# A change to a kernel

A Trainium2 kernel in Tile for eight cores. Each change is traced through the code before it is run; then its result is given, and at the end why.

## The inputs

From the reference program:

~~~python
kernel_name = 'mk_flamingo_gated_d1_seqx_r8_892359'
~~~

The reference program's inputs, by name, type and shape, before any split over the cores:

~~~text
x: bfloat16 [4, 256, 256]
ctx_512: bfloat16 [4, 256, 64]
g_xattn: bfloat16 [1]
g_ffn: bfloat16 [1]
L0_xattn_W: bfloat16 [1, 128]
L0_xattn_b: bfloat16 [1]
L0_ffn_w_router: bfloat16 [256, 32]
L0_ffn_corr_bias: bfloat16 [32]
L0_ffn_gate_w: bfloat16 [32, 256, 176]
L0_ffn_up_w: bfloat16 [32, 256, 176]
L0_ffn_down_w: bfloat16 [32, 176, 256]
L0_ffn_sh_gate_w: bfloat16 [256, 352]
L0_ffn_sh_up_w: bfloat16 [256, 352]
L0_ffn_sh_down_w: bfloat16 [352, 256]
~~~

## The kernel

This version passes the check below.

~~~python
import concourse.bass as bass
import concourse.tile as tile
from concourse import mybir
from concourse.libnrt import get_dma_mask_from_physical, logical_to_physical_core_id, PhysicalAddress
from concourse.masks import make_identity
ACT = mybir.ActivationFunctionType
ALU = mybir.AluOpType
AX = mybir.AxisListType
F32 = mybir.dt.float32
BF = mybir.dt.bfloat16
ET = mybir.EngineType
P = 128
H = 256
M = 176
NE = 32
TOK = 256
NCH = 11
BIG = 1.0e30
SPINS = (9, 2, 2, 1, 2, 1)
def input_shard_spec():
    tq = ("core_a", "core_b")
    return {
        "x": (tq, None, None),
        "ctx_512": (tq, None, None),
        "L0_ffn_gate_w": ("hbm", None, None),
        "L0_ffn_up_w": ("hbm", None, None),
        "L0_ffn_down_w": ("hbm", None, None),
        "L0_ffn_sh_gate_w": (None, "hbm"),
        "L0_ffn_sh_up_w": (None, "hbm"),
        "L0_ffn_sh_down_w": ("hbm", None),
    }
def sender_mask(arm, rank):
    base = arm.logical - arm.logical % 8
    dst = logical_to_physical_core_id(base, arm.node_id_4)
    return get_dma_mask_from_physical(logical_to_physical_core_id(base + rank, arm.node_id_4), dst)
def kernel(tc, ins, outs):
    nc = tc.nc
    out = outs[0]
    x_d = ins["x"]
    ctx_d = ins["ctx_512"]
    from contextlib import ExitStack
    with ExitStack() as es:
        cst = es.enter_context(tc.sbuf_pool(name="cst", bufs=1))
        wts = es.enter_context(tc.sbuf_pool(name="wts", bufs=1))
        act = es.enter_context(tc.sbuf_pool(name="act", bufs=1))
        wk = es.enter_context(tc.sbuf_pool(name="wk", bufs=5))
        ps = es.enter_context(tc.psum_pool(name="ps", bufs=7))
        pj = es.enter_context(tc.psum_pool(name="pj", bufs=1))
        e16 = nc.vector.snap((nc.vector.partition_id() % 2) * 16)
        f16 = nc.vector.snap(16 - e16)
        es.enter_context(tc.manual_schedule(engines={ET.PE, ET.Activation, ET.DVE, ET.Pool, ET.SP}))
        def bank(dt=F32, name="mm"):
            return ps.tile([P, 2, TOK], dt, name=name, tag="mm")
        identb = cst.tile([P, P], BF, name="identb")
        make_identity(nc, identb[:])
        x_sb = act.tile([P, 2, H], BF, name="x_sb")
        nc.sync.dma_start(out=x_sb[:], in_=x_d[0].rearrange("(t p) h -> p t h", p=P))
        ctx_sb = act.tile([P, 2, 64], BF, name="ctx_sb")
        nc.scalar.dma_start(out=ctx_sb[:], in_=ctx_d[0].rearrange("(t p) d -> p t d", p=P))
        gb = cst.tile([P, 3], BF, name="gb")
        for i, n in enumerate(("g_xattn", "g_ffn")):
            nc.gpsimd.dma_start(out=gb[:, i:i + 1], in_=ins[n][:].partition_broadcast(P))
        wcol = cst.tile([64, 2], BF, name="wcol")
        nc.sync.dma_start(out=wcol[:], in_=ins["L0_xattn_W"][:].rearrange("o (c p) -> p (o c)", p=64))
        nc.scalar.dma_start(out=gb[:, 2:3], in_=ins["L0_xattn_b"][:].partition_broadcast(P))
        cb_bias = cst.tile([P, NE], BF, name="cb_bias")
        wr = cst.tile([P, 2, NE], BF, name="wr")
        nc.gpsimd.dma_start(out=wr[:], in_=ins["L0_ffn_w_router"][:].rearrange("(p j) e -> p j e", j=2))
        nc.gpsimd.dma_start(out=cb_bias[:], in_=ins["L0_ffn_corr_bias"][:].partition_broadcast(P))
        shg = wts.tile([P, 2, M], BF, name="shg")
        nc.sync.dma_start(out=shg[:], in_=ins["L0_ffn_sh_gate_w"][:].rearrange("(p j) m -> p j m", j=2))
        shu = wts.tile([P, 2, M], BF, name="shu")
        nc.sync.dma_start(out=shu[:], in_=ins["L0_ffn_sh_up_w"][:].rearrange("(p j) m -> p j m", j=2))
        shc = wts.tile([P, 2, P], BF, name="shc")
        raw = {}
        wgt = {}
        for g in range(2):
            for nm, key in (("g", "L0_ffn_gate_w"), ("u", "L0_ffn_up_w")):
                wgt[nm, g] = wts.tile([P, 2, 8, M], BF, name=f"w{nm}{g}")
                src = ins[key][8 * g:8 * g + 8]
                if (nm, g) == ("u", 1):
                    for j in range(2):
                        nc.sync.dma_start(out=wgt[nm, g][:, j], in_=src.rearrange("e (p j) m -> j p e m", j=2)[j])
                else:
                    raw[nm, g] = wts.tile([P, 8, 2, M], BF, name=f"r{nm}{g}")
                    nc.sync.dma_start(out=raw[nm, g][:], in_=src.rearrange("e (p j) m -> p e j m", j=2))
        wd = []
        for g in range(2):
            c = wts.tile([P, NCH, H], BF, name=f"wd{g}")
            nc.sync.dma_start(out=c[:], in_=ins["L0_ffn_down_w"][8 * g:8 * g + 8].rearrange("e (q c) h -> (e q) c h", c=NCH))
            wd.append(c)
        shd = wts.tile([P, 2, H], BF, name="shd")
        nc.sync.dma_start(out=shd[:, 0, :], in_=ins["L0_ffn_sh_down_w"][0:P])
        nc.sync.dma_start(out=shd[:M - P, 1, :], in_=ins["L0_ffn_sh_down_w"][P:M])
        def reorder(copy, nm, g, j):
            copy(wgt[nm, g][:, j], raw[nm, g][:, :, j, :])
        warm = cst.tile([P, 1], F32, name="warm")
        nc.vector.memset(warm[:], 0.0)
        nc.scalar.activation(warm[:], warm[:], ACT.Silu)
        nhalf = cst.tile([P, 2], F32, name="nhalf")
        nc.vector.memset(nhalf[:], -0.5)
        onesb = cst.tile([P, TOK], BF, name="onesb")
        nc.vector.memset(onesb[:], -1.0 / 32.0)
        dyn = cst.tile([P, NE], F32, name="dyn")
        rv = [act.tile([P, 8, H], BF, name=f"rv{t}") for t in range(2)]
        recv = [r[:, 1:8, :] for r in rv]
        nc.vector.memset(recv[0], 0.0)
        nc.vector.memset(shc[:], 0.0)
        nc.vector.memset(dyn[:, bass.ds(e16, 1)], 0.0)
        nc.vector.memset(dyn[:, bass.ds(f16, 1)], 0.0)
        ident = cst.tile([P, P], F32, name="ident")
        nc.vector.tensor_copy(ident[:], identb[:])
        junk = pj.tile([P, TOK], F32, name="junk")
        def spin(n):
            for _ in range(n):
                nc.tensor.matmul(junk[:], onesb[:, 0:P], onesb[:], start=True, stop=True)
        spin(SPINS[0])
        tg = cst.tile([P, 2], F32, name="tg")
        nc.scalar.activation(tg[:], gb[:, 0:2], ACT.Tanh)
        pc = ps.tile([64, TOK], BF, name="pc", tag="mm")
        for t in range(2):
            nc.tensor.transpose(pc[:, t * P:(t + 1) * P], ctx_sb[:, t, :], identb[:])
        spin(SPINS[1])
        ctxT = act.tile([64, TOK], BF, name="ctxT")
        st1 = act.tile([P, 2, 6], F32, name="st1")
        mv1 = act.tile([P, 2, 2], F32, name="mv1")
        rs1 = act.tile([P, 2], F32, name="rs1")
        for t in range(2):
            nc.vector.bn_stats(st1[:, t, :], x_sb[:, t, :])
        for t in range(2):
            nc.vector.bn_aggr(mv1[:, t, :], st1[:, t, :])
        ve = act.tile([P, 2], F32, name="ve")
        nc.vector.tensor_scalar(ve[:, 0:1], mv1[:, 0, 1:2], 1e-5, None, ALU.add)
        nc.vector.tensor_copy(ctxT[:], pc[:])
        nc.vector.tensor_scalar(ve[:, 1:2], mv1[:, 1, 1:2], 1e-5, None, ALU.add)
        for t in range(2):
            nc.gpsimd.tensor_tensor(rs1[:, t:t + 1], ve[:, t:t + 1], nhalf[:, 0:1], ALU.pow)
        hb = cst.tile([P, 1], F32, name="hb")
        nc.vector.tensor_scalar(hb[:], gb[:, 2:3], 0.5, None, ALU.mult)
        tg4 = cst.tile([P, 1], F32, name="tg4")
        nc.vector.tensor_scalar(tg4[:], tg[:, 0:1], 0.4, None, ALU.mult)
        k03 = cst.tile([P, 1], F32, name="k03")
        nc.vector.tensor_scalar(k03[:], tg[:, 0:1], 0.3, None, ALU.mult)
        pi = ps.tile([P, 2], F32, name="pi", tag="mm")
        for t in range(2):
            nc.tensor.matmul(pi[:, t:t + 1], ctxT[:, t * P:(t + 1) * P], wcol[:, 0:1], start=True, stop=True)
        pz = ps.tile([P, TOK], F32, name="pz", tag="mm")
        nc.tensor.matmul(pz[:], wcol[:, 1:2].to_broadcast([64, P]), ctxT[:], start=True, stop=True)
        sb = act.tile([P, 2], F32, name="sb")
        s1 = act.tile([P, 2], F32, name="s1")
        y = act.tile([P, 2, H], F32, name="y")
        nc.vector.tensor_scalar(s1[:, 0:1], rs1[:, 0:1], tg4[:, 0:1], 1.0, ALU.mult, ALU.add)
        nc.vector.tensor_scalar(sb[:], pi[:], 0.5, hb[:, 0:1], ALU.mult, ALU.add)
        nc.vector.tensor_scalar(y[:, 0, :], x_sb[:, 0, :], s1[:, 0:1], None, ALU.mult)
        th = act.tile([P, 2, TOK], F32, name="th")
        sth = act.tile([P, 2], F32, name="sth")
        for t in range(2):
            nc.scalar.activation(th[:, t, :], pz[:], ACT.Tanh, bias=sb[:, t:t + 1], scale=0.5, accum_out=sth[:, t:t + 1])
        pm = ps.tile([P, NE], F32, name="pm", tag="mm")
        for j in range(2):
            nc.tensor.matmul(pm[:], onesb[:, 0:P], wr[:, j, :], start=(j == 0), stop=(j == 1))
        spin(SPINS[2])
        mx = act.tile([P, 2], F32, name="mx")
        z = act.tile([P, 2, H + 1], F32, name="z")
        nmean = act.tile([P, 2], F32, name="nmean")
        nk3 = cst.tile([P, 1], F32, name="nk3")
        nc.vector.tensor_scalar(nk3[:], tg[:, 0:1], -0.3 / H, None, ALU.mult)
        nc.vector.tensor_scalar(s1[:, 1:2], rs1[:, 1:2], tg4[:, 0:1], 1.0, ALU.mult, ALU.add)
        for t in range(2):
            nc.gpsimd.tensor_tensor(mx[:, t:t + 1], mv1[:, t, 0:1], s1[:, t:t + 1], ALU.mult)
            nc.gpsimd.tensor_scalar(nmean[:, t:t + 1], sth[:, t:t + 1], nk3[:, 0:1], mx[:, t:t + 1], ALU.mult, ALU.subtract)
            nc.gpsimd.tensor_scalar(z[:, t, H:H + 1], nmean[:, t:t + 1], -1.0, (1e-5 * H) ** 0.5, ALU.mult, ALU.add)
        nc.vector.scalar_tensor_tensor(z[:, 0, 0:H], th[:, 0, :], k03[:, 0:1], y[:, 0, :], ALU.mult, ALU.add)
        nc.vector.tensor_scalar(y[:, 1, :], x_sb[:, 1, :], s1[:, 1:2], None, ALU.mult)
        tf16 = cst.tile([P, 1], F32, name="tf16")
        nc.vector.tensor_scalar(tf16[:], tg[:, 1:2], 16.0, None, ALU.mult)
        nc.vector.scalar_tensor_tensor(z[:, 1, 0:H], th[:, 1, :], k03[:, 0:1], y[:, 1, :], ALU.mult, ALU.add)
        sq = act.tile([P, 2, H + 1], F32, name="sq")
        ssq = act.tile([P, 2], F32, name="ssq")
        ptf = [ps.tile([P, 2, P], F32, name=f"ptf{t}", tag="mm") for t in range(2)]
        for t in range(2):
            nc.scalar.activation(sq[:, t, :], z[:, t, :], ACT.Square, bias=nmean[:, t:t + 1], accum_out=ssq[:, t:t + 1])
            v = z[:, t, 0:H].rearrange("p (h j) -> p j h", j=2)
            for j in range(2):
                nc.tensor.transpose(ptf[t][:, j, :], v[:, j, :], ident[:])
            spin(SPINS[3 + t])
        wrc = cst.tile([P, 2, NE], F32, name="wrc")
        for d, o16 in ((0, e16), (16, f16)):
            nc.vector.scalar_tensor_tensor(wrc[:, :, d:d + 16], wr[:, :, bass.ds(o16, 16)], 8.0,
                                           pm[:, bass.ds(o16, 16)].unsqueeze(1).to_broadcast([P, 2, 16]), ALU.mult, ALU.add)
        rs2 = act.tile([P, 2], F32, name="rs2")
        xTf = act.tile([P, 2, 2, P], F32, name="xTf")
        for t in range(2):
            nc.gpsimd.tensor_tensor(rs2[:, t:t + 1], ssq[:, t:t + 1], nhalf[:, 0:1], ALU.pow)
            if t == 0:
                for w, o in ((shg, 0), (shu, 64)):
                    nc.gpsimd.tensor_copy(shc[:, :, o:o + M - P], w[:, :, P:M])
            (nc.vector.tensor_copy if t == 0 else nc.scalar.copy)(xTf[:, t], ptf[t][:])
        reorder(nc.gpsimd.tensor_copy, "g", 0, 0)
        def logits(t):
            for j in range(2):
                nc.tensor.matmul(pl[:, t, :], xTf[:, t, j, :], wrc[:, j, :], start=(j == 0), stop=(j == 1))
        xfb = act.tile([P, 2, H], BF, name="xfb")
        pt = [ps.tile([P, 2, P], BF, name=f"pt{t}", tag="mm") for t in range(2)]
        xT = act.tile([P, 2, TOK], BF, name="xT")
        for t in range(2):
            nc.vector.tensor_scalar(xfb[:, t, :], z[:, t, 0:H], nmean[:, t:t + 1], rs2[:, t:t + 1], ALU.add, ALU.mult)
            v = xfb[:, t, :].rearrange("p (h j) -> p j h", j=2)
            for j in range(2):
                nc.tensor.transpose(pt[t][:, j, :], v[:, j, :], identb[:])
            if t == 0:
                spin(SPINS[5])
        nc.scalar.copy(xT[:, :, 0:P], pt[0][:])
        reorder(nc.vector.tensor_copy, "g", 0, 1)
        nc.vector.tensor_copy(xT[:, :, P:TOK], pt[1][:])
        reorder(nc.vector.tensor_copy, "u", 0, 0)
        reorder(nc.vector.tensor_copy, "u", 0, 1)
        m1 = act.tile([P, 2], F32, name="m1")
        ntg = cst.tile([P, 1], F32, name="ntg")
        nc.vector.tensor_tensor(m1[:], mv1[:, :, 0], rs1[:], ALU.mult)
        nc.vector.tensor_scalar(ntg[:], tg[:, 0:1], -0.4, None, ALU.mult)
        s2 = act.tile([P, 2], F32, name="s2")
        nc.vector.tensor_scalar(s2[:], m1[:], ntg[:, 0:1], k03[:, 0:1], ALU.mult, ALU.add)
        sc = act.tile([P, 2, NE], F32, name="sc")
        nc.gpsimd.memset(recv[1], 0.0)
        cc = es.enter_context(tc.collective(replica_groups=[list(range(8))], shared_outs=[recv[0], recv[1]], sems=3))
        xhalf = act.tile([P, 2, H], F32, name="xhalf")
        for t in range(2):
            nc.gpsimd.tensor_scalar(xhalf[:, t, :], z[:, t, 0:H], s2[:, t:t + 1], 0.5, ALU.add, ALU.mult)
        hT = act.tile([P, 24, TOK], BF, name="hT")
        cb = act.tile([P, 2, TOK], BF, name="cb")
        def gw(k, j, nm):
            return wgt[nm, k // 11][:, j].rearrange("p e m -> p (e m)")[:, (k % 11)::11]
        st = {}
        def mm(q, nm):
            pp = bank(F32, "p" + nm)
            for i in range(2):
                for j in range(2):
                    nc.tensor.matmul(pp[:, i, :], gw(2 * q + i, j, nm), xT[:, j, :], start=(j == 0), stop=(j == 1))
            st[nm, q] = pp
        def silu(q):
            st["s", q] = wk.tile([P, 2, TOK], BF, name="s")
            nc.scalar.activation(st["s", q][:], st["g", q][:], ACT.Silu, scale=16.0)
        def gates(q):
            mm(q, "g")
            silu(q)
        def ups(q):
            mm(q, "u")
        def prod(q):
            u = wk.tile([P, 2, TOK], BF, name="u", bufs=8)
            nc.vector.tensor_tensor(u[:], st["u", q][:], st["s", q][:], ALU.mult)
            st["h", q] = u
        def prod_shared():
            n = M - P
            nc.vector.tensor_tensor(hT[:, 22, :], st["u", 11][:], st["s", 11][:, 0, :], ALU.mult)
            nc.vector.tensor_tensor(hT[:n, 23, :], st["g", 11][64:64 + n, 1, :], st["s", 11][:n, 1, :], ALU.mult)
        def comb_mul(q, eng):
            if q == 5:
                cbv = cb[:]
            else:
                cbv = cb[:, (2 * q) // 11:(2 * q) // 11 + 1, :].to_broadcast([P, 2, TOK])
            eng.tensor_tensor(hT[:, 2 * q:2 * q + 2, :], st["h", q][:], cbv, ALU.mult)
        cb5 = cst.tile([P, NE], F32, name="cb5")
        sfc = act.tile([P, 2, NE], F32, name="sfc")
        pr = act.tile([P, 16, 6], F32, name="pr")
        gs = act.tile([P, 16], F32, name="gs")
        g8 = act.tile([P, 2, 8], F32, name="g8")
        pen = act.tile([P, 16], F32, name="pen")
        sg = act.tile([P, 2, NE], F32, name="sg")
        msk = act.tile([P, 2, NE], F32, name="msk")
        m8 = act.tile([P, 2, 8], F32, name="m8")
        comb = act.tile([P, 2, 16], F32, name="comb")
        cl = act.tile([P, 2, 16, 16], BF, name="cl")
        def first(t):
            tt = slice(t * P, (t + 1) * P)
            for dst, w in ((pg11[:, 0, tt], shg), (pg11[:, 1, tt], shc), (pu11[:, tt], shu)):
                for j in range(2):
                    nc.tensor.matmul(dst, w[:, j, 0:P], xT[:, j, tt], start=(j == 0), stop=(j == 1))
        pg11 = bank(F32, "pg")
        pu11 = ps.tile([P, TOK], F32, name="pu11", tag="mm")
        st["g", 11], st["u", 11] = pg11, pu11
        first(0)
        first(1)
        silu(11)
        gates(0)
        pl = ps.tile([P, 2, NE], F32, name="pl", tag="mm")
        for t in range(2):
            logits(t)
            nc.scalar.activation(sc[:, t, :], pl[:, t, :], ACT.Tanh, scale=rs2[:, t:t + 1])
        prod_shared()
        ups(0)
        gates(1)
        for d, o16 in ((0, e16), (16, f16)):
            nc.vector.tensor_scalar(cb5[:, d:d + 16], cb_bias[:, bass.ds(o16, 16)], 0.5, None, ALU.add)
        nc.vector.tensor_scalar(sg[:], sc[:], 0.5, 0.5, ALU.mult, ALU.add)
        nc.vector.scalar_tensor_tensor(sfc[:], sc[:], 0.5, cb5[:].unsqueeze(1).to_broadcast([P, 2, NE]), ALU.mult, ALU.add)
        s4 = sfc[:].rearrange("p t (g k) -> p (t g) k", k=4)
        prod(0)
        nc.vector.tensor_tensor(pr[:, :, 0:3], s4[:, :, 0:3], s4[:, :, 1:4], ALU.add)
        nc.vector.tensor_tensor(pr[:, :, 3:5], s4[:, :, 0:2], s4[:, :, 2:4], ALU.add)
        nc.vector.tensor_tensor(pr[:, :, 5:6], s4[:, :, 0:1], s4[:, :, 3:4], ALU.add)
        nc.vector.tensor_reduce(gs[:], pr[:], AX.X, ALU.max)
        for t in range(2):
            nc.vector.max(g8[:, t, :], gs[:, 8 * t:8 * t + 8])
        for t in range(2):
            nc.vector.tensor_scalar(pen[:, 8 * t:8 * t + 8], gs[:, 8 * t:8 * t + 8], g8[:, t, 3:4], -BIG, ALU.is_lt, ALU.mult)
        reorder(nc.gpsimd.tensor_copy, "g", 1, 0)
        reorder(nc.gpsimd.tensor_copy, "g", 1, 1)
        ups(1)
        prod(1)
        nc.vector.tensor_tensor(msk[:].rearrange("p t (g k) -> p (t g) k", k=4), s4, pen[:].unsqueeze(2).to_broadcast([P, 16, 4]), ALU.add)
        for t in range(2):
            nc.vector.max(m8[:, t, :], msk[:, t, :])
        for t in range(2):
            nc.vector.scalar_tensor_tensor(comb[:, t, :], msk[:, t, 0:16], m8[:, t, 5:6], sg[:, t, 0:16], ALU.is_ge, ALU.mult)
        gates(2)
        ups(2)
        prod(2)
        nc.vector.tensor_copy(cl[:], comb[:].unsqueeze(3).to_broadcast([P, 2, 16, 16]))
        gates(3)
        ups(3)
        prod(3)
        gates(4)
        pcb = bank(F32, "pcb")
        for g in range(2):
            for t in range(2):
                nc.tensor.matmul(pcb[:, g, t * P:(t + 1) * P], cl[:, t, 8 * g:8 * g + 8, :].rearrange("p a b -> p (a b)"), identb[:], start=True, stop=True)
        nc.scalar.copy(cb[:], pcb[:])
        ups(4)
        prod(4)
        todo = [1, 3, 5, 7, 9]
        for q in (0, 2, 4):
            comb_mul(q, nc.gpsimd)
        for q in range(5, 11):
            gates(q)
            ups(q)
            prod(q)
            if q in (6, 8):
                comb_mul(q, nc.gpsimd)
            while todo and todo[0] < q:
                comb_mul(todo.pop(0), nc.vector)
                if q < 10:
                    break
        comb_mul(10, nc.vector)
        ORDER = [22, 23] + list(range(22))
        part = [r[:, 0, :] for r in rv]
        def down(t, c0, c1):
            acc = ps.tile([P, c1 - c0], F32, name=f"acc{t}_{c0}", tag="mm")
            for i, k in enumerate(ORDER):
                if k < 22:
                    lhsT, rhs = hT[:, k, t * P:(t + 1) * P], wd[k // 11][:, k % 11, c0:c1]
                else:
                    n = P if k == 22 else M - P
                    lhsT, rhs = hT[:n, k, t * P:(t + 1) * P], shd[:n, k - 22, c0:c1]
                nc.tensor.matmul(acc[:], lhsT, rhs, start=(i == 0), stop=(i == 23))
            nc.vector.scalar_tensor_tensor(part[t][:, c0:c1], acc[:], tf16[:, 0:1], xhalf[:, t, c0:c1], ALU.mult, ALU.add)
        def exchange(first, pieces):
            for arm in tc.SwitchCoreId([ET.Pool], n=256):
                rank = arm.logical % 8
                if rank == 0 and first == 0:
                    cc.wait_entry_barrier(synchronizes=[])
                for i, (t, c0, c1) in enumerate(pieces, first):
                    if rank != 0:
                        dst_phys = logical_to_physical_core_id(arm.logical - rank, arm.node_id_4)
                        dpa = PhysicalAddress.from_phys(dst_phys, node_id=arm.node_id_4)
                        cc.remote_dma(rv[t][:, rank, c0:c1], part[t][:, c0:c1], remote_sem=cc.sems[i], pid=dpa.pnc,
                                      routing_id=dpa.rid, dma_engine_mask=sender_mask(arm, rank))
                    else:
                        tot = sum(bin(sender_mask(arm, r)).count("1") for r in range(1, 8))
                        cc.wait_inc(cc.sems[i], tot, acquire=[rv[t][:, 1:8, c0:c1]])
        o = [act.tile([P, 4, H], BF, name=f"o{t}") for t in range(2)]
        def finish(t, c0, c1):
            nc.vector.tensor_tensor(o[t][:, :, c0:c1], rv[t][:, 0:8:2, c0:c1], rv[t][:, 1:8:2, c0:c1], ALU.add)
        def store(t, c0, c1):
            with tc.If(pid_sp == 0):
                nc.sync.dma_start(out=out[:, t * P:(t + 1) * P, c0:c1].rearrange("b p h -> p b h"), in_=o[t][:, :, c0:c1])
        C = 176
        pid_sp = nc.sync.partition_id()
        down(0, 0, H)
        exchange(0, [(0, 0, H)])
        finish(0, 0, H)
        store(0, 0, H)
        down(1, 0, C)
        down(1, C, H)
        exchange(1, [(1, 0, C), (1, C, H)])
        finish(1, 0, C)
        finish(1, C, H)
        store(1, 0, H)
~~~

## The check

Each version is built for the chip and then run in the instruction-level simulator with its race detector on. The run must end, and the outputs must be finite and agree with the reference within bounds. A version can fail by a data race, a semaphore race, a deadlock, NaN or inf, wrong values, a read of memory that it has not written, or a refusal by the build. The simulator fills memory that was never written with NaN and refuses most reads of bytes that still belong to an earlier tile. Tile gives a tile its slot at its first write; tiles of one tag take their slots in the order in which the code first writes them, while other ready work may be reordered; a deadlock over slots is found when the kernel is built.

## Change 1, to the kernel above

~~~diff
--- before.py
+++ after.py
@@ -16,7 +16,7 @@
 TOK = 256
 NCH = 11
 BIG = 1.0e30
-SPINS = (9, 2, 2, 1, 2, 1)
+SPINS = (9, 2, 5, 1, 2, 3)
 def input_shard_spec():
     tq = ("core_a", "core_b")
     return {
@@ -72,6 +72,10 @@
         shu = wts.tile([P, 2, M], BF, name="shu")
         nc.sync.dma_start(out=shu[:], in_=ins["L0_ffn_sh_up_w"][:].rearrange("(p j) m -> p j m", j=2))
         shc = wts.tile([P, 2, P], BF, name="shc")
+        hT = act.tile([P, 24, TOK], BF, name="hT")
+        nc.gpsimd.memset(hT[:, 23, :], 0.0)
+        shd = wts.tile([P, 2, H], BF, name="shd")
+        nc.gpsimd.memset(shd[:, 1, :], 0.0)
         raw = {}
         wgt = {}
         for g in range(2):
@@ -89,7 +93,6 @@
             c = wts.tile([P, NCH, H], BF, name=f"wd{g}")
             nc.sync.dma_start(out=c[:], in_=ins["L0_ffn_down_w"][8 * g:8 * g + 8].rearrange("e (q c) h -> (e q) c h", c=NCH))
             wd.append(c)
-        shd = wts.tile([P, 2, H], BF, name="shd")
         nc.sync.dma_start(out=shd[:, 0, :], in_=ins["L0_ffn_sh_down_w"][0:P])
         nc.sync.dma_start(out=shd[:M - P, 1, :], in_=ins["L0_ffn_sh_down_w"][P:M])
         def reorder(copy, nm, g, j):
@@ -104,7 +107,7 @@
         dyn = cst.tile([P, NE], F32, name="dyn")
         rv = [act.tile([P, 8, H], BF, name=f"rv{t}") for t in range(2)]
         recv = [r[:, 1:8, :] for r in rv]
-        nc.vector.memset(recv[0], 0.0)
+        nc.vector.memset(recv[0].bitcast(F32), 0.0)
         nc.vector.memset(shc[:], 0.0)
         nc.vector.memset(dyn[:, bass.ds(e16, 1)], 0.0)
         nc.vector.memset(dyn[:, bass.ds(f16, 1)], 0.0)
@@ -125,16 +128,15 @@
         st1 = act.tile([P, 2, 6], F32, name="st1")
         mv1 = act.tile([P, 2, 2], F32, name="mv1")
         rs1 = act.tile([P, 2], F32, name="rs1")
-        for t in range(2):
+        ve = act.tile([P, 2], F32, name="ve")
+        def var(t):
             nc.vector.bn_stats(st1[:, t, :], x_sb[:, t, :])
-        for t in range(2):
             nc.vector.bn_aggr(mv1[:, t, :], st1[:, t, :])
-        ve = act.tile([P, 2], F32, name="ve")
-        nc.vector.tensor_scalar(ve[:, 0:1], mv1[:, 0, 1:2], 1e-5, None, ALU.add)
+            nc.vector.tensor_scalar(ve[:, t:t + 1], mv1[:, t, 1:2], 1e-5, None, ALU.add)
+            nc.gpsimd.tensor_tensor(rs1[:, t:t + 1], ve[:, t:t + 1], nhalf[:, 0:1], ALU.pow)
+        var(0)
         nc.vector.tensor_copy(ctxT[:], pc[:])
-        nc.vector.tensor_scalar(ve[:, 1:2], mv1[:, 1, 1:2], 1e-5, None, ALU.add)
-        for t in range(2):
-            nc.gpsimd.tensor_tensor(rs1[:, t:t + 1], ve[:, t:t + 1], nhalf[:, 0:1], ALU.pow)
+        var(1)
         hb = cst.tile([P, 1], F32, name="hb")
         nc.vector.tensor_scalar(hb[:], gb[:, 2:3], 0.5, None, ALU.mult)
         tg4 = cst.tile([P, 1], F32, name="tg4")
@@ -149,8 +151,8 @@
         sb = act.tile([P, 2], F32, name="sb")
         s1 = act.tile([P, 2], F32, name="s1")
         y = act.tile([P, 2, H], F32, name="y")
+        nc.vector.tensor_scalar(sb[:], pi[:], 0.5, hb[:, 0:1], ALU.mult, ALU.add)
         nc.vector.tensor_scalar(s1[:, 0:1], rs1[:, 0:1], tg4[:, 0:1], 1.0, ALU.mult, ALU.add)
-        nc.vector.tensor_scalar(sb[:], pi[:], 0.5, hb[:, 0:1], ALU.mult, ALU.add)
         nc.vector.tensor_scalar(y[:, 0, :], x_sb[:, 0, :], s1[:, 0:1], None, ALU.mult)
         th = act.tile([P, 2, TOK], F32, name="th")
         sth = act.tile([P, 2], F32, name="sth")
@@ -170,6 +172,8 @@
             nc.gpsimd.tensor_tensor(mx[:, t:t + 1], mv1[:, t, 0:1], s1[:, t:t + 1], ALU.mult)
             nc.gpsimd.tensor_scalar(nmean[:, t:t + 1], sth[:, t:t + 1], nk3[:, 0:1], mx[:, t:t + 1], ALU.mult, ALU.subtract)
             nc.gpsimd.tensor_scalar(z[:, t, H:H + 1], nmean[:, t:t + 1], -1.0, (1e-5 * H) ** 0.5, ALU.mult, ALU.add)
+        for w, o in ((shg, 0), (shu, 64)):
+            nc.vector.tensor_copy(shc[:, :, o:o + M - P], w[:, :, P:M])
         nc.vector.scalar_tensor_tensor(z[:, 0, 0:H], th[:, 0, :], k03[:, 0:1], y[:, 0, :], ALU.mult, ALU.add)
         nc.vector.tensor_scalar(y[:, 1, :], x_sb[:, 1, :], s1[:, 1:2], None, ALU.mult)
         tf16 = cst.tile([P, 1], F32, name="tf16")
@@ -192,9 +196,6 @@
         xTf = act.tile([P, 2, 2, P], F32, name="xTf")
         for t in range(2):
             nc.gpsimd.tensor_tensor(rs2[:, t:t + 1], ssq[:, t:t + 1], nhalf[:, 0:1], ALU.pow)
-            if t == 0:
-                for w, o in ((shg, 0), (shu, 64)):
-                    nc.gpsimd.tensor_copy(shc[:, :, o:o + M - P], w[:, :, P:M])
             (nc.vector.tensor_copy if t == 0 else nc.scalar.copy)(xTf[:, t], ptf[t][:])
         reorder(nc.gpsimd.tensor_copy, "g", 0, 0)
         def logits(t):
@@ -222,12 +223,11 @@
         s2 = act.tile([P, 2], F32, name="s2")
         nc.vector.tensor_scalar(s2[:], m1[:], ntg[:, 0:1], k03[:, 0:1], ALU.mult, ALU.add)
         sc = act.tile([P, 2, NE], F32, name="sc")
-        nc.gpsimd.memset(recv[1], 0.0)
+        nc.gpsimd.memset(recv[1].bitcast(F32), 0.0)
         cc = es.enter_context(tc.collective(replica_groups=[list(range(8))], shared_outs=[recv[0], recv[1]], sems=3))
         xhalf = act.tile([P, 2, H], F32, name="xhalf")
         for t in range(2):
             nc.gpsimd.tensor_scalar(xhalf[:, t, :], z[:, t, 0:H], s2[:, t:t + 1], 0.5, ALU.add, ALU.mult)
-        hT = act.tile([P, 24, TOK], BF, name="hT")
         cb = act.tile([P, 2, TOK], BF, name="cb")
         def gw(k, j, nm):
             return wgt[nm, k // 11][:, j].rearrange("p e m -> p (e m)")[:, (k % 11)::11]
@@ -286,6 +286,7 @@
         pl = ps.tile([P, 2, NE], F32, name="pl", tag="mm")
         for t in range(2):
             logits(t)
+        for t in range(2):
             nc.scalar.activation(sc[:, t, :], pl[:, t, :], ACT.Tanh, scale=rs2[:, t:t + 1])
         prod_shared()
         ups(0)
@@ -350,8 +351,7 @@
                 if k < 22:
                     lhsT, rhs = hT[:, k, t * P:(t + 1) * P], wd[k // 11][:, k % 11, c0:c1]
                 else:
-                    n = P if k == 22 else M - P
-                    lhsT, rhs = hT[:n, k, t * P:(t + 1) * P], shd[:n, k - 22, c0:c1]
+                    lhsT, rhs = hT[:, k, t * P:(t + 1) * P], shd[:, k - 22, c0:c1]
                 nc.tensor.matmul(acc[:], lhsT, rhs, start=(i == 0), stop=(i == 23))
             nc.vector.scalar_tensor_tensor(part[t][:, c0:c1], acc[:], tf16[:, 0:1], xhalf[:, t, c0:c1], ALU.mult, ALU.add)
         def exchange(first, pieces):
~~~

### Trace

1. The diff, hunk by hunk.
 - `SPINS`: entry 2 goes 2→5, entry 5 goes 1→3; more matmuls into `junk` (pool `pj`).
 - `hT` and `shd` are created earlier; two Pool memsets are added, on `hT[:, 23, :]` and `shd[:, 1, :]`; the later declarations are removed.
 - `recv[0]` (DVE) and `recv[1]` (Pool) are zeroed through `.bitcast(F32)`.
 - The statistics are regrouped in `var(t)`; `sb` and `s1[:, 0:1]` swap places on DVE.
 - The `shc` copies from `shg`/`shu` move from Pool to DVE.
 - Both `logits(t)` are issued before the two Tanh activations on `sc`.
 - In `down`, chunk k=23 contracts over 128 partitions instead of 48.

2. `spin` writes only `junk[:]`, the single `pj` tile of 256 fp32 (1 KiB), with `start=True, stop=True`. Its operands are `onesb`, written by `nc.vector.memset(onesb[:], -1.0 / 32.0)`. Could extra spins interrupt an accumulation? `spin(SPINS[2])` follows the two `pm` matmuls, the second with stop. `spin(SPINS[5])` follows two finished transposes into `pt[0]`. By the Trainium skill's PSUM page `first_mm` clears bits in its own bank only, and `junk` has a bank of its own beside the seven of `ps`. No other engine reads `junk`. Only time changes.

3. The new zeroing and k=23. The old form used `hT[:48, 23]` and `shd[:48, 1]`. The new one reads all 128 partitions.
 - `hT[:, 23, :]`: Pool memset over 128 partitions, then `prod_shared` on DVE writes `hT[:n, 23, :]` with n = 176−128 = 48. Partitions 48..127 keep 0.0.
 - `shd[:, 1, :]`: Pool memset, then `nc.sync.dma_start(out=shd[:M - P, 1, :], ...)` fills partitions 0..47; 48..127 stay 0.0.
 - k=22: `shd[:, 0, :]` gets 128 rows from `[0:P]`, and `hT[:, 22, :]` is written on all partitions. k−22 gives 0 and 1, both in range.
 The extra 80 rows therefore contribute 0·0, finite, and the sum is unchanged.
 Is each overwrite ordered after its memset? Both pass through the same tile objects, so write-after-write edges arise from Pool to SP's DMA and from Pool to DVE; Tile makes these semaphores. No later line makes a second `hT` or `shd`, since both old declarations are deleted.

4. Can SP's wait on the Pool memset close a cycle? Pool's queue before it holds `make_identity`'s share, the DMA issues for `gb`, `wr` and `cb_bias`, then the memsets. None of them waits on weights from SP. SP's `shd` DMA comes after the other weight loads, whose destinations are fresh. The queue order is acyclic. Both are SBUF targets, so Pool's lack of a PSUM port does not matter. Space: the same tiles, `bufs=1`, moved only; no growth.

5. The bitcast. `rv[t]` is `[P, 8, 256]` in bf16, and `recv` is `r[:, 1:8, :]`: byte offset 512, 7·256·2 = 3584 contiguous bytes per partition. As fp32 this is `[P, 7, 128]`, 7·128·4 = 3584 bytes, start divisible by 4. 0.0 has the same bits in both dtypes. Does it cover everything `finish` later reads? `rv[t][:, 0:8:2]` and `rv[t][:, 1:8:2]` touch slots 0 to 7; slot 0 is `part[t]`, written by `down`, and slots 1..7 are zeroed, then filled by the remote DMAs. The same bytes of the same tile are touched, so `shared_outs` still follows both memsets: `recv[0]` far earlier, `recv[1]` on the line before `cc`. The bitcast method's own code is not printed; the view it needs has an even unit-stride last dimension, so a halved last dimension is the natural outcome.

6. `var(t)`. Trip 0: `bn_stats` on `x_sb[:, 0]`, `bn_aggr` to `mv1[:, 0]`, `ve[:, 0:1]`, and Pool's pow to `rs1[:, 0:1]`. Then the `ctxT` copy, then trip 1 on column 1. `st1`, `mv1`, `rs1` and `ve` exist before the function; `nhalf` is memset earlier. DVE's short back-to-back dependent ops need real waits, as the Vector engine page warns that DRAIN does not protect a same-engine read; these go through ordinary tile accesses, so Tile's dependency tracking sees them. `ctxT` waits for `pc`, whose transposes need only `ctx_sb` and `identb`. Trip 1 after it does not feed PE's transposes. No cycle.

7. The swap. `sb` reads `pi` and `hb`; `hb` is written above. `pi` comes from PE with `ctxT` (already earlier in DVE's order) and `wcol`. `s1[:, 0:1]` needs `rs1` from Pool, which depends on trip 0 only. Neither needs the other. DVE's `sb` is the only reader of `pi`, and frees its slot earlier than before.

8. `shc`. DVE order: `memset(shc)`, much later the copies to columns 0:48 and 64:112 from `w[:, :, 128:176]`. Both sources come from SP loads early in SP's queue, before the first `raw` load and before the `shd` DMA, so DVE waits on nothing that waits on DVE. The reader is `first(t)` on PE, far later in code. Remaining columns 48:64 and 112:128 stay zero, so `silu(11)` over all partitions remains defined. Pool loses two copies between its `rs2[:, 0:1]` and `rs2[:, 1:2]`; no one relied on those as an ordering.

9. `logits`. `pl` is one bank: 2·32·4 = 256 bytes. Group t=0: j=0 start, j=1 stop. Group t=1: start clears the bank's bits, not its data, and t=0 never accumulates again, so `pl[:, 0, :]` survives. ACT's two Tanh reads now follow both groups, with PE's writes and ACT's reads of this bank still ordered by Tile's bank tracking. Does ACT's order feed back? `silu(11)`, `silu(0)`, then the two Tanh, as before; PE's `logits(1)` loses a wait on ACT.

10. Slots of tag `mm`, seven: pc 0, pi 1, pz 2, pm 3, ptf0 4, ptf1 5, pt0 6, pt1 0, pg11 1, pu11 2, pg(0) 3, pl 4, pu(0) 5, pg(1) 6. First writes keep this order. Releases needed: pt1 needs the `ctxT` copy; pg11 needs `sb`; pu11 needs both `th`; pg(0) needs `wrc`; pl needs `xTf[:, 0]`; pu(0) needs `xTf[:, 1]`; pg(1) needs the `xT[:, :, 0:P]` copy. All stand before their successors' DVE and ACT consumers. pu(3) takes pl's slot 4 after pu(1) 0, pg(2) 1, pu(2) 2, pg(3) 3; the Tanh pair precedes `silu(1)` on ACT. No cycle.

11. Weighing. Every hunk traced keeps values and order. The riskiest new access is PE's full read of `hT[:, 23]` and `shd[:, 1]`, closed by the two Pool memsets preceding the partial writes. The residual doubt is the bitcast of a slice, a build matter, with shape and alignment in its favour. The forecast is a pass.

Verdict before the run: it passes the check (chance of passing: 90 in 100).

### Result

The version passed the check.

## Why change 1 passed

A near version read memory that it had not written, or went out of bounds:

~~~text
concourse.bass_interp.WorkerFailure: Worker process crashed during simulation: 1 (exit code 1), 2 (exit code 1), 3 (exit code 1), 4 (exit code 1), 5 (exit code 1), 6 (exit code 1), 7 (exit code 1), 8 (exit code 1)
Worker 1 raised RuntimeError: Attempt to read data for sbuf tensor shd_158 (id: 26) accessed memory that's potentially conflicting with
- shd_140 (line 75, id: 16)
(The other workers' errors are in this exception's `raised`, and on stderr.)
~~~

From that version to this one:

~~~diff
--- before.py
+++ after.py
@@ -73,4 +73,6 @@
         nc.sync.dma_start(out=shu[:], in_=ins["L0_ffn_sh_up_w"][:].rearrange("(p j) m -> p j m", j=2))
         shc = wts.tile([P, 2, P], BF, name="shc")
+        hT = act.tile([P, 24, TOK], BF, name="hT")
+        nc.gpsimd.memset(hT[:, 23, :], 0.0)
         shd = wts.tile([P, 2, H], BF, name="shd")
         nc.gpsimd.memset(shd[:, 1, :], 0.0)
@@ -92,5 +94,4 @@
             nc.sync.dma_start(out=c[:], in_=ins["L0_ffn_down_w"][8 * g:8 * g + 8].rearrange("e (q c) h -> (e q) c h", c=NCH))
             wd.append(c)
-        shd = wts.tile([P, 2, H], BF, name="shd")
         nc.sync.dma_start(out=shd[:, 0, :], in_=ins["L0_ffn_sh_down_w"][0:P])
         nc.sync.dma_start(out=shd[:M - P, 1, :], in_=ins["L0_ffn_sh_down_w"][P:M])
@@ -107,5 +108,5 @@
         rv = [act.tile([P, 8, H], BF, name=f"rv{t}") for t in range(2)]
         recv = [r[:, 1:8, :] for r in rv]
-        nc.vector.memset(recv[0][:, :, 0:2], 0.0)
+        nc.vector.memset(recv[0].bitcast(F32), 0.0)
         nc.vector.memset(shc[:], 0.0)
         nc.vector.memset(dyn[:, bass.ds(e16, 1)], 0.0)
@@ -223,11 +224,9 @@
         nc.vector.tensor_scalar(s2[:], m1[:], ntg[:, 0:1], k03[:, 0:1], ALU.mult, ALU.add)
         sc = act.tile([P, 2, NE], F32, name="sc")
-        nc.gpsimd.memset(recv[1][:, :, 0:2], 0.0)
+        nc.gpsimd.memset(recv[1].bitcast(F32), 0.0)
         cc = es.enter_context(tc.collective(replica_groups=[list(range(8))], shared_outs=[recv[0], recv[1]], sems=3))
         xhalf = act.tile([P, 2, H], F32, name="xhalf")
         for t in range(2):
             nc.gpsimd.tensor_scalar(xhalf[:, t, :], z[:, t, 0:H], s2[:, t:t + 1], 0.5, ALU.add, ALU.mult)
-        hT = act.tile([P, 24, TOK], BF, name="hT")
-        nc.gpsimd.memset(hT[:, 23, :], 0.0)
         cb = act.tile([P, 2, TOK], BF, name="cb")
         def gw(k, j, nm):
~~~

The easiest place to break was the widened k=23 read in `down`, `shd[:, k - 22, c0:c1]` with `hT[:, k, ...]`. The DMA `shd[:M - P, 1, :]` fills only 48 partitions of that chunk and `prod_shared` fills 48 of `hT[:, 23, :]`, so the other 80 must come from memsets of the very tiles that are read.

In this version they do. `shd` is created once, `nc.gpsimd.memset(shd[:, 1, :], 0.0)` covers it, and the DMAs and matmuls use that same tile. `hT` is likewise created once, before its memset, so the extra rows add 0·0.

The near version kept a second `shd = wts.tile([P, 2, H], BF, name="shd")` after the memset. The pool has `bufs=1` and a tile's default tag is its name, so both used one slot. The DMAs and matmuls then used the new tile, whose partitions 48 to 127 of chunk 1 had only been written under the old one. The message says this: reading `shd_158` touched memory potentially conflicting with `shd_140`. The reading instruction is not named; it is likely the k=23 matmul. The check's stated rule decides: most reads of bytes that still belong to an earlier tile are refused. Deleting the second declaration removes the cause.

On a chip. No chip run of this version is shown, and a pass in the simulator leaves that open.

The trace in hindsight. The forecast was right. Step 3 decided it with "No later line makes a second `hT` or `shd`", whose `shd` half is what the near version breaks (it too made `hT` only once, and it zeroed only two columns of each `recv` slot, which the message does not concern); the closing step credits only the memsets, which the near version had too. Step 5 is false where it says slots 1..7 are "then filled by the remote DMAs": every send targets rank 0, so on ranks 1 to 7 those slots keep their zeros, and `finish` reads them there. Step 5's bitcast shape was a guess, since the method is not printed; the build's acceptance and the pass settle it for this kernel. Step 10's slot numbers rest on an assumed rotation of the seven slots; the pass shows only that no deadlock was found. Step 6's "does not feed PE's transposes" holds for those into `pc`, but not for all: trip 1 feeds those into `ptf[1]` through `rs1`, `s1` and `z`.

To carry over. When a change moves a tile's creation earlier so that it can be memset for a widened read, check that the later creation under the same name is deleted, since in a one-buffer pool a second tile takes the slot without inheriting the written bytes.
